# Reordering the prologue of a fused graph-attention kernel: PE warm-up, V projection, and the Q/K split and stacking steps across PE, ACT and DVE

A Trainium2 kernel in raw Bass, reviewed for correctness before it was run.

## The reference

~~~python
import numpy as np
import jax
import jax.numpy as jnp
def _softmax(x, axis=-1):
    return jax.nn.softmax(x, axis=axis)
def _gelu(x):
    return jax.nn.gelu(x, approximate=True)
def _silu(x):
    return jax.nn.silu(x)
def _sigmoid(x):
    return jax.nn.sigmoid(x)
def _layernorm(x, axis=-1, eps=1e-05):
    m = jnp.mean(x, axis=axis, keepdims=True)
    v = jnp.var(x, axis=axis, keepdims=True)
    return (x - m) / jnp.sqrt(v + eps)
def _scatter_add(tgt, idx, src, axis=0):
    return tgt.at[idx].add(src)
def _segment_sum(src, seg, n):
    return jax.ops.segment_sum(src, seg, n)
kernel_name = 'mk_adj_preln_d1_adj_r2_3db841'
def setup_inputs(seed: int=0):
    np.random.seed(seed)
    _w = jnp.asarray
    def _rec_inputs():
        import jax
        import jax.numpy as jnp
        _gk = jax.random.key(seed)
        x = -0.001547 + 1.001 * jax.random.normal(jax.random.fold_in(_gk, 1), (512, 128), jnp.float32)
        _a = jax.random.bernoulli(jax.random.fold_in(_gk, 2), 0.00390625, (512, 512))
        _a = jnp.logical_or(_a, jnp.swapaxes(_a, -1, -2))
        _a = jnp.logical_or(_a, jnp.eye(512, dtype=bool))
        adj = _a.astype(jnp.int32)
        return (x, adj)
    x, adj = _rec_inputs()
    def _L0_gnn_setup():
        import jax, jax.numpy as jnp
        import numpy as np
        BT, BN, D, H = (512, 512, 128, 8)
        DH = D // H
        key = jax.random.key(seed)
        ks = jax.random.split(key, 16)
        s = 1.0 / np.sqrt(D)
        return {'h_target': jax.random.normal(ks[0], (BT, D), jnp.float32), 'h_neigh': jax.random.normal(ks[1], (BN, D), jnp.float32), 'adjacency': jax.random.randint(ks[2], (BT, BN), 0, 2, jnp.int32), 'edge_types': jax.random.randint(ks[3], (BT, BN), 0, 2, jnp.int32), 'Wq': jax.random.normal(ks[4], (D, D), jnp.float32) * s, 'bq': jnp.zeros((D,), jnp.float32), 'Wk': jax.random.normal(ks[5], (D, D), jnp.float32) * s, 'bk': jnp.zeros((D,), jnp.float32), 'Wv': jax.random.normal(ks[6], (D, D), jnp.float32) * s, 'bv': jnp.zeros((D,), jnp.float32), 'Wo': jax.random.normal(ks[7], (D, D), jnp.float32) * s, 'bo': jnp.zeros((D,), jnp.float32), 'E': jax.random.normal(ks[8], (2, D), jnp.float32)}
    _L0_gnn_all = _L0_gnn_setup()
    _L0_gnn_in = {k: v for k, v in _L0_gnn_all.items() if k in ('h_neigh', 'Wq', 'bq', 'Wk', 'bk', 'Wv', 'bv', 'Wo', 'bo', 'E')}
    del _L0_gnn_all
    return {'x': x, 'adj': adj, 'L0_gnn_h_neigh': _L0_gnn_in['h_neigh'], 'L0_gnn_Wq': _L0_gnn_in['Wq'], 'L0_gnn_bq': _L0_gnn_in['bq'], 'L0_gnn_Wk': _L0_gnn_in['Wk'], 'L0_gnn_bk': _L0_gnn_in['bk'], 'L0_gnn_Wv': _L0_gnn_in['Wv'], 'L0_gnn_bv': _L0_gnn_in['bv'], 'L0_gnn_Wo': _L0_gnn_in['Wo'], 'L0_gnn_bo': _L0_gnn_in['bo'], 'L0_gnn_E': _L0_gnn_in['E']}
def reference(x, adj, L0_gnn_h_neigh, L0_gnn_Wq, L0_gnn_bq, L0_gnn_Wk, L0_gnn_bk, L0_gnn_Wv, L0_gnn_bv, L0_gnn_Wo, L0_gnn_bo, L0_gnn_E):
    import jax
    import jax.numpy as jnp
    def _L0_gnn_ref(h_target, h_neigh, adjacency, edge_types, Wq, bq, Wk, bk, Wv, bv, Wo, bo, E):
        import jax, jax.numpy as jnp
        import numpy as np
        BT, BN, D, H = (512, 512, 128, 8)
        DH = D // H
        Bt, d = h_target.shape
        Bn = h_neigh.shape[0]
        msg = h_neigh[None, :, :] + E[edge_types]
        q = (h_target @ Wq.T + bq).reshape(Bt, H, DH)
        k = (msg @ Wk.T + bk).reshape(Bt, Bn, H, DH)
        v = (msg @ Wv.T + bv).reshape(Bt, Bn, H, DH)
        scores = jnp.einsum('bhd,bnhd->bhn', q, k) / np.sqrt(DH).astype(np.float32)
        mask = adjacency[:, None, :] == 0
        scores = jnp.where(mask, jnp.float32(-1000000000.0), scores)
        attn = jax.nn.softmax(scores, axis=-1)
        attn = jnp.where(mask, jnp.float32(0.0), attn)
        out = jnp.einsum('bhn,bnhd->bhd', attn, v).reshape(Bt, d)
        return out @ Wo.T + bo
    h = jnp.maximum(_layernorm(x, axis=-1), 0.0)
    x = x + _L0_gnn_ref(h, L0_gnn_h_neigh, adj, adj, L0_gnn_Wq, L0_gnn_bq, L0_gnn_Wk, L0_gnn_bk, L0_gnn_Wv, L0_gnn_bv, L0_gnn_Wo, L0_gnn_bo, L0_gnn_E)
    return x
_drawn_inputs = setup_inputs
def setup_inputs(seed=0):
    import zlib
    import numpy as np
    out = dict(_drawn_inputs(seed))
    spreads = {'L0_gnn_bq': (0.0, 0.368),
     'L0_gnn_bk': (0.0, 0.8),
     'L0_gnn_bv': (0.0, 0.1),
     'L0_gnn_bo': (0.0, 0.1)}
    factors = {}
    for name, (base, spread) in spreads.items():
        noise = np.random.default_rng([zlib.crc32(name.encode()), seed]).standard_normal(out[name].shape)
        drawn = base * np.exp(spread * noise) if base else spread * noise
        out[name] = jnp.asarray(drawn.astype(out[name].dtype))
    for name, factor in factors.items():
        out[name] = (out[name] * factor).astype(out[name].dtype)
    return out
~~~

## The kernel before

This version passed the check below.

~~~python
from contextlib import ExitStack
import concourse.bass as bass
from concourse import mybir
B, N, D, H = 512, 512, 128, 8
DH = D // H
P = 128
BT, NT = B // P, N // P
PARTS = 3
Q_SLOTS = (0, 1, 2, 0, 1, 0)
K_SLOTS = (2, 1, 0, 1, 0, 0)
Q_PLACES = (0, 1, 2)
K_PLACES = (2, 1, 0)
SLOT_RUNS = ((0, 3), (3, 2), (5, 1))
PICKED = 2
PAIR_ROWS = DH * len(Q_SLOTS)
MAX_ROWS = 2
STACK = PAIR_ROWS + MAX_ROWS
G = 2
HG = H // G
CT = P // HG
MASKED = -(2.0**30)
FLOOR = -(2.0**29)
TINY = 1e-30
EPS = 1e-5
A_BANKS = (0, 1)
A_AHEAD = 6
B_BANKS = (2, 3, 4)
ACC_BANK, MAX_BANK, MISC_BANK = 5, 6, 7
PV_AT = HG * NT + 1
K_BANK, Q_BANKS, HT_BANK, WARM_BANK, V_BANK = 0, (2, 5), 3, 6, 7
PICK_BANKS = {"k": (4, 6), "q": (1, 3)}
POOL_TILE = 3
HALVES = 2
HB, HT_TILES = B // HALVES, BT // HALVES
TAIL_ACC, TAIL_SUMS, TAIL_SPREAD, TAIL_OUT = (5, 0), (1, 6), (7, 2), (3, 4)
WARM_UP = 7
KEEP_WARM = 1
DVE_MASKED = H * NT - A_AHEAD
def gnn_kernel(nc, x_in, adj_b, adj_n, pack_k, pack_w, bias_rows, out):
    f32, bf16, i32 = mybir.dt.float32, mybir.dt.bfloat16, mybir.dt.int32
    ACT = mybir.ActivationFunctionType
    ALU = mybir.AluOpType
    ctx = ExitStack()
    with ctx:
        def sb(name, shape, dt=f32):
            return ctx.enter_context(nc.sbuf_tensor(name, shape, dt))
        def sem(name):
            return ctx.enter_context(nc.semaphore(name))
        part_dram = {
            "q": nc.dram_tensor("q_parts_dram", (PARTS, D, B), bf16, kind="Internal").ap(),
            "k": nc.dram_tensor("k_parts_dram", (PARTS, D, N), bf16, kind="Internal").ap(),
        }
        xt = sb("xt", [P, BT, D])
        xn = sb("xn", [P, BT, D])
        stats = sb("stats", [P, BT, 6])
        mean_var = sb("mean_var", [P, BT, 2])
        std = sb("std", [P, BT])
        rstd = sb("rstd", [P, BT])
        eps = sb("eps", [P, 1])
        warm = sb("warm", [P, 1])
        warm2 = sb("warm2", [P, 1])
        hT = sb("hT", [P, B])
        pk = sb("pk", [P, N + D + 4])
        hnT, wkT = pk[:, 0:N], pk[:, N:N + D]
        bq_col, bk_col, e1_col = (pk[:, N + D + i:N + D + i + 1] for i in range(3))
        pw = sb("pw", [P, 4 * D])
        wqT, wvT = pw[:, 0:D], pw[:, D:2 * D]
        brow = sb("brow", [P, 2 * D])
        bv_row, bo_row = brow[:, 0:D], brow[:, D:2 * D]
        msgT = sb("msgT", [P, N])
        parts = {"q": sb("q_parts", [P, PARTS, B], bf16), "k": sb("k_parts", [P, PARTS, N], bf16)}
        QS = sb("QS", [P, H, B], bf16)
        KS = sb("KS", [P, H, N], bf16)
        adj_b_sb = sb("adj_b_sb", [P, BT * N], i32)
        adj_n_sb = sb("adj_n_sb", [P, NT * B], i32)
        mask_b = sb("mask_b", [P, BT, N], bf16)
        mask_n = sb("mask_n", [P, NT, B], bf16)
        V = sb("V", [P, NT, H, CT])
        masked_scores = sb("masked_scores", [P, len(A_BANKS), N], bf16)
        masked_n = sb("masked_n", [P, H * NT - DVE_MASKED, B])
        row_max = sb("row_max", [P, H, BT])
        neg_max = sb("neg_max", [P, H, BT, MAX_ROWS], bf16)
        prob = sb("prob", [P, H, NT, B])
        ident = sb("ident", [P, P])
        ident16 = sb("ident16", [P, P], bf16)
        minus16 = sb("minus16", [P, P], bf16)
        warm_up = sb("warm_up", [P, 512], bf16)
        pick = {"q": sb("q_pick", [P, PARTS, PICKED, PAIR_ROWS], bf16),
                "k": sb("k_pick", [P, PARTS, PICKED, PAIR_ROWS], bf16)}
        pick_sum = sb("pick_sum", [P, HG])
        U = sb("U", [P, G, B])
        sums = sb("sums", [P, G, BT * HG])
        recip = sb("recip", [P, G, BT * HG])
        recip_rows = sb("recip_rows", [P, G, BT * P])
        ctxT = sb("ctxT", [P, G, B])
        resid = sb("resid", [P, BT, D])
        partial = sb("partial", [P, BT, D])
        y = sb("y", [P, BT, D])
        ps = ctx.enter_context(nc.psum_tensor("ps", [P, 8, 512], f32))
        x_loaded, pk_loaded, pw_loaded, rows_loaded = (
            sem("x_loaded"), sem("pk_loaded"), sem("pw_loaded"), sem("rows_loaded"))
        adj_b_loaded, adj_n_loaded = sem("adj_b_loaded"), sem("adj_n_loaded")
        part_written = {"q": sem("q_part_written"), "k": sem("k_part_written")}
        stacked = {"q": sem("q_stacked"), "k": sem("k_stacked")}
        stored = [sem(f"stored{i}") for i in range(HALVES)]
        eps_set, idents_zero, idents_ready, pick_ready, ones_ready = (
            sem("eps_set"), sem("idents_zero"), sem("idents_ready"), sem("pick_ready"), sem("ones_ready"))
        msg_ready, stats_ready, mean_ready, std_ready, rstd_ready, xn_ready = (
            sem("msg_ready"), sem("stats_ready"), sem("mean_ready"), sem("std_ready"), sem("rstd_ready"),
            sem("xn_ready"))
        xT_ready, hT_ready = sem("xT_ready"), sem("hT_ready")
        projected = {"q": sem("q_projected"), "k": sem("k_projected")}
        part_ready = {"q": sem("q_part_ready"), "k": sem("k_part_ready")}
        q_half_ready = sem("q_half_ready")
        part_taken = {"q": sem("q_part_taken"), "q_half": sem("q_half_taken"), "k": sem("k_part_taken")}
        picked = {"q": sem("q_picked"), "k": sem("k_picked")}
        pick_placed = {"q": sem("q_pick_placed"), "k": sem("k_pick_placed")}
        warm_set, picks_zero, picks_set = sem("warm_set"), sem("picks_zero"), sem("picks_set")
        v_projected, v_ready = sem("v_projected"), sem("v_ready")
        mask_b_ready, mask_n_ready, mask_n_pool_ready = (
            sem("mask_b_ready"), sem("mask_n_ready"), sem("mask_n_pool_ready"))
        masked_ready = sem("masked_ready")
        scores_b, max_found, high_ready, max_split, max_turned, max_placed = (
            sem("scores_b"), sem("max_found"), sem("high_ready"), sem("max_split"), sem("max_turned"),
            sem("max_placed"))
        scores_n, exp_done, pv_done, u_ready = sem("scores_n"), sem("exp_done"), sem("pv_done"), sem("u_ready")
        sums_turned, sums_safe, recip_ready, recip_repeated, recip_spread, ctx_ready = (
            sem("sums_turned"), sem("sums_safe"), sem("recip_ready"), sem("recip_repeated"), sem("recip_spread"),
            sem("ctx_ready"))
        out_projected, resid_ready, partial_ready, y_ready = (
            sem("out_projected"), sem("resid_ready"), sem("partial_ready"), sem("y_ready"))
        block = ctx.enter_context(nc.Block())
        @block.sync
        def _(sp):
            sp.dma_start(xt[:, :, :], x_in).then_inc(x_loaded, 16)
            sp.dma_start(pw[:, :], pack_w).then_inc(pw_loaded, 16)
            for name, stack, slots, places in (("k", KS, K_SLOTS, K_PLACES), ("q", QS, Q_SLOTS, Q_PLACES)):
                sp.wait_ge(part_ready[name], PARTS)
                if name == "q":
                    sp.wait_ge(q_half_ready, PARTS)
                sp.dma_start(part_dram[name].rearrange("s f b -> f s b"), parts[name][:, :, :]).then_inc(
                    part_written[name], 16)
                sp.wait_ge(part_written[name], 16)
                rows = part_dram[name].rearrange("s (d h) b -> (s d) h b", h=H)
                for slot, length in SLOT_RUNS:
                    place = places[slots[slot]]
                    sp.dma_start(stack[DH * slot:DH * (slot + length), PICKED:H, :],
                                 rows[DH * place:DH * (place + length), PICKED:H, :]).then_inc(stacked[name], 16)
            sp.wait_ge(y_ready, 1)
            sp.dma_start(out[:, 0:HT_TILES * D], y[:, 0:HT_TILES, :]).then_inc(stored[0], 16)
            sp.wait_ge(stored[0], 16)
        @block.gpsimd
        def _(pool):
            nc.gpsimd.memset(eps[:, :], EPS).then_inc(eps_set, 1)
            nc.gpsimd.memset(ident[:, :], 0.0)
            nc.gpsimd.memset(ident16[:, :], 0.0)
            nc.gpsimd.memset(minus16[:, :], 0.0)
            nc.gpsimd.memset(pick_sum[:, :], 0.0).then_inc(idents_zero, 1)
            pool.wait_ge(idents_zero, 1)
            for m, value in ((ident16, 1.0), (ident, 1.0), (minus16, -1.0)):
                nc.gpsimd.affine_select(out=m[:, :], in_=m[:, :], compare_op=ALU.not_equal, fill=value, base=0,
                                        pattern=[[-1, P]], channel_multiplier=1).then_inc(idents_ready, 1)
            nc.gpsimd.affine_select(out=pick_sum[:, :], in_=pick_sum[:, :], compare_op=ALU.not_equal, fill=1.0,
                                    base=-DH, pattern=[[-CT, HG]], channel_multiplier=1).then_inc(pick_ready, 1)
            nc.gpsimd.memset(V[:, :, :, :], 1.0).then_inc(ones_ready, 1)
            pool.wait_ge(ones_ready, 1)
            nc.gpsimd.memset(KS[PAIR_ROWS:STACK, :, :], 1.0).then_inc(ones_ready, 1)
            pool.wait_ge(ones_ready, 2)
            pool.wait_ge(x_loaded, 16)
            pool.wait_ge(rows_loaded, 16)
            nc.gpsimd.tensor_tensor(resid[:, :, :], xt[:, :, :],
                                    bo_row.rearrange("p (t c) -> p t c", t=1).to_broadcast([P, BT, D]),
                                    ALU.add).then_inc(resid_ready, 1)
            pool.wait_ge(adj_b_loaded, 16)
            pool.wait_ge(resid_ready, 1)
            nc.gpsimd.tensor_scalar(mask_b[:, POOL_TILE, :], adj_b_sb[:, POOL_TILE * N:BT * N], 0.0, MASKED,
                                    ALU.is_equal, ALU.mult).then_inc(mask_b_ready, 1)
            pool.wait_ge(adj_n_loaded, 16)
            for t in (POOL_TILE - 1, POOL_TILE):
                nc.gpsimd.tensor_scalar(mask_n[:, t, :], adj_n_sb[:, t * B:(t + 1) * B], 0.0, MASKED,
                                        ALU.is_equal, ALU.mult).then_inc(mask_n_pool_ready, 1)
        @block.scalar
        def _(act):
            act.dma_start(pk[:, :], pack_k).then_inc(pk_loaded, 16)
            act.dma_start(brow[:, :], bias_rows.to_broadcast([P, 2 * D])).then_inc(rows_loaded, 16)
            act.dma_start(adj_b_sb[:, :], adj_b).then_inc(adj_b_loaded, 16)
            act.dma_start(adj_n_sb[:, :], adj_n).then_inc(adj_n_loaded, 16)
            act.wait_ge(eps_set, 1)
            nc.scalar.activation(warm[:, :], eps[:, :], ACT.Sqrt)
            def take_part(name, bank, bias, place, n, width):
                if n == 0:
                    act.wait_ge(projected[name], 1)
                else:
                    act.wait_ge(part_taken[name], n)
                nc.scalar.activation(parts[name][:, place, 0:width], ps[:, bank, 0:width], ACT.Identity,
                                     bias=bias).then_inc(part_ready[name], 1)
            def place_stack(name, stack, h):
                act.wait_ge(picked[name], h + 1)
                nc.scalar.activation(stack[0:PAIR_ROWS, h, :], ps[0:PAIR_ROWS, PICK_BANKS[name][h], :],
                                     ACT.Copy).then_inc(pick_placed[name], 1)
            act.wait_ge(mean_ready, 1)
            nc.scalar.activation(std[:, :], mean_var[:, :, 1], ACT.Sqrt, bias=eps[:, :]).then_inc(std_ready, 1)
            for n in range(PARTS):
                take_part("k", K_BANK, bk_col, K_PLACES[n], n, N)
            place_stack("k", KS, 0)
            for n in range(PARTS):
                take_part("q", Q_BANKS[0], bq_col, Q_PLACES[n], n, HB)
            place_stack("q", QS, 0)
            place_stack("q", QS, 1)
            nc.scalar.activation(warm2[:, :], eps[:, :], ACT.Exp)
            def place_max(h):
                act.wait_ge(max_turned, h + 1)
                nc.scalar.activation(QS[PAIR_ROWS:STACK, h, :], ps[PAIR_ROWS:STACK, MAX_BANK, :],
                                     ACT.Copy).then_inc(max_placed, 1)
            place_max(0)
            for h in range(H):
                for t in range(NT):
                    k = h * NT + t
                    if k < DVE_MASKED:
                        act.wait_ge(scores_n, k + 1)
                        scores = ps[:, B_BANKS[k % len(B_BANKS)], :]
                    else:
                        act.wait_ge(masked_ready, k + 1 - DVE_MASKED)
                        scores = masked_n[:, k - DVE_MASKED, :]
                    nc.scalar.activation(prob[:, h, t, :], scores, ACT.Exp, scale=DH ** -0.5).then_inc(exp_done, 1)
                    if t == 2 and h + 1 < H:
                        place_max(h + 1)
                    if k == PV_AT + 2 * NT - 1:
                        act.wait_ge(pv_done, 1)
                        nc.scalar.activation(U[:, 0, :], ps[:, ACC_BANK, :], ACT.Copy).then_inc(u_ready, 1)
            for i in range(HALVES):
                act.wait_ge(pv_done, 2 + i)
                nc.scalar.activation(U[:, 1, i * HB:(i + 1) * HB], ps[:, TAIL_ACC[i], 0:HB], ACT.Copy).then_inc(
                    u_ready, 1)
            act.wait_ge(y_ready, 2)
            act.dma_start(out[:, HT_TILES * D:BT * D], y[:, HT_TILES:BT, :]).then_inc(stored[1], 16)
            act.wait_ge(stored[1], 16)
        @block.vector
        def _(dve):
            nc.vector.memset(warm_up[:, :], 1.0).then_inc(warm_set, 1)
            nc.vector.memset(pick["q"][:, :, :, :], 0.0).then_inc(picks_zero, 1)
            nc.vector.memset(pick["k"][:, :, :, :], 0.0).then_inc(picks_zero, 1)
            dve.wait_ge(picks_zero, 2)
            dve.wait_ge(idents_ready, 1)
            by_head = ident16[:, :].rearrange("p (d h) -> p h d", h=H)
            for name, slots in (("q", Q_SLOTS), ("k", K_SLOTS)):
                for slot in range(len(slots)):
                    last = nc.vector.tensor_copy(
                        pick[name][:, slots[slot], :, DH * slot:DH * (slot + 1)], by_head[:, 0:PICKED, :])
            last.then_inc(picks_set, 1)
            dve.wait_ge(x_loaded, 16)
            for t in range(BT):
                last = nc.vector.bn_stats(stats[:, t, :], xt[:, t, :])
            last.then_inc(stats_ready, 1)
            dve.wait_ge(stats_ready, 1)
            for t in range(BT):
                last = nc.vector.bn_aggr(mean_var[:, t, :], stats[:, t, :])
            last.then_inc(mean_ready, 1)
            dve.wait_ge(pk_loaded, 16)
            nc.vector.tensor_scalar(msgT[:, :], hnT, e1_col, None, ALU.add).then_inc(msg_ready, 1)
            dve.wait_ge(std_ready, 1)
            nc.vector.reciprocal(rstd[:, :], std[:, :]).then_inc(rstd_ready, 1)
            dve.wait_ge(mean_ready, 1)
            dve.wait_ge(rstd_ready, 1)
            for t in range(BT):
                nc.vector.tensor_scalar(xn[:, t, :], xt[:, t, :], mean_var[:, t, 0:1], rstd[:, t:t + 1],
                                        ALU.subtract, ALU.mult).then_inc(xn_ready, 1)
            dve.wait_ge(xT_ready, 1)
            nc.vector.tensor_scalar(hT[:, :], ps[:, HT_BANK, :], 0.0, None, ALU.max).then_inc(hT_ready, 1)
            dve.wait_ge(adj_b_loaded, 16)
            nc.vector.tensor_scalar(mask_b[:, 0:POOL_TILE, :],
                                    adj_b_sb[:, 0:POOL_TILE * N].rearrange("p (t n) -> p t n", n=N), 0.0, MASKED,
                                    ALU.is_equal, ALU.mult).then_inc(mask_b_ready, 1)
            def place_v(t):
                nc.vector.tensor_tensor(
                    V[:, t, :, 0:DH], ps[:, V_BANK, t * D:(t + 1) * D].rearrange("p (h d) -> p h d", h=H),
                    bv_row.rearrange("p (h d) -> p h d", h=H), ALU.add).then_inc(v_ready, 1)
            dve.wait_ge(v_projected, 1)
            dve.wait_ge(ones_ready, 1)
            dve.wait_ge(rows_loaded, 16)
            for n in range(PARTS):
                if n == 0:
                    dve.wait_ge(projected["q"], 2)
                else:
                    dve.wait_ge(part_taken["q_half"], n)
                nc.vector.tensor_scalar(parts["q"][:, Q_PLACES[n], HB:B], ps[:, Q_BANKS[1], 0:HB], bq_col, None,
                                        ALU.add).then_inc(q_half_ready, 1)
                place_v(n)
            place_v(NT - 1)
            dve.wait_ge(picked["k"], PICKED)
            nc.vector.tensor_copy(KS[0:PAIR_ROWS, 1, :], ps[0:PAIR_ROWS, PICK_BANKS["k"][1], :]).then_inc(
                pick_placed["k"], 1)
            dve.wait_ge(adj_n_loaded, 16)
            nc.vector.tensor_scalar(mask_n[:, 0:POOL_TILE - 1, :],
                                    adj_n_sb[:, 0:(POOL_TILE - 1) * B].rearrange("p (t b) -> p t b", b=B), 0.0,
                                    MASKED, ALU.is_equal, ALU.mult).then_inc(mask_n_ready, 1)
            dve.wait_ge(mask_b_ready, 2)
            for h in range(H):
                for t in range(BT):
                    k = h * BT + t
                    dve.wait_ge(scores_b, k + 1)
                    nc.vector.tensor_tensor_reduce(
                        out=masked_scores[:, k % len(A_BANKS), :], in0=ps[:, A_BANKS[k % len(A_BANKS)], :], in1=mask_b[:, t, :],
                        scale=1.0, scalar=FLOOR, op0=ALU.add, op1=ALU.max,
                        accum_out=row_max[:, h, t:t + 1]).then_inc(max_found, 1)
                dve.wait_ge(max_found, (h + 1) * BT)
                nc.vector.tensor_scalar(neg_max[:, h, :, 0], row_max[:, h, :], -1.0, None,
                                        ALU.mult).then_inc(high_ready, 1)
                dve.wait_ge(high_ready, h + 1)
                nc.vector.scalar_tensor_tensor(out=neg_max[:, h, :, 1], in0=row_max[:, h, :], scalar=-1.0,
                                               in1=neg_max[:, h, :, 0], op0=ALU.mult,
                                               op1=ALU.subtract).then_inc(max_split, 1)
            def invert_sums(step, bank, g, first, tiles):
                at = slice(first * HG, (first + tiles) * HG)
                dve.wait_ge(sums_turned, step + 1)
                nc.vector.tensor_scalar(sums[:, g, at], ps[:, bank, at], TINY, None, ALU.max).then_inc(sums_safe, 1)
                dve.wait_ge(sums_safe, step + 1)
                nc.vector.reciprocal(recip[:, g, at], sums[:, g, at]).then_inc(recip_ready, 1)
                dve.wait_ge(recip_ready, step + 1)
                nc.vector.tensor_copy(
                    recip_rows[:, g, first * P:(first + tiles) * P].rearrange("p (j c) -> p j c", c=CT),
                    recip[:, g, at].rearrange("p (j c) -> p j c", c=1).to_broadcast([P, tiles * HG, CT]),
                ).then_inc(recip_repeated, 1)
            def normalise(step, bank, g, first, tiles):
                at = slice(first * P, (first + tiles) * P)
                dve.wait_ge(recip_spread, step + 1)
                nc.vector.tensor_tensor(ctxT[:, g, at], ps[:, bank, at], U[:, g, at], ALU.mult).then_inc(ctx_ready, 1)
            def mask_scores(k):
                dve.wait_ge(scores_n, k + 1)
                nc.vector.tensor_tensor(masked_n[:, k - DVE_MASKED, :], ps[:, B_BANKS[k % len(B_BANKS)], :],
                                        mask_n[:, k % NT, :], ALU.add).then_inc(masked_ready, 1)
            mask_scores(DVE_MASKED)
            mask_scores(DVE_MASKED + 1)
            invert_sums(0, MISC_BANK, 0, 0, BT)
            mask_scores(DVE_MASKED + 2)
            mask_scores(DVE_MASKED + 3)
            normalise(0, MISC_BANK, 0, 0, BT)
            mask_scores(DVE_MASKED + 4)
            mask_scores(DVE_MASKED + 5)
            dve.wait_ge(out_projected, 1)
            dve.wait_ge(resid_ready, 1)
            nc.vector.tensor_tensor(partial[:, :, :], ps[:, MISC_BANK, :].rearrange("p (t c) -> p t c", t=BT),
                                    resid[:, :, :], ALU.add).then_inc(partial_ready, 1)
            for i in range(HALVES):
                invert_sums(1 + i, TAIL_SUMS[i], 1, i * HT_TILES, HT_TILES)
            for i in range(HALVES):
                normalise(1 + i, TAIL_SPREAD[i], 1, i * HT_TILES, HT_TILES)
            dve.wait_ge(partial_ready, 1)
            for i in range(HALVES):
                tiles = slice(i * HT_TILES, (i + 1) * HT_TILES)
                dve.wait_ge(out_projected, 2 + i)
                nc.vector.tensor_tensor(y[:, tiles, :],
                                        ps[:, TAIL_OUT[i], :].rearrange("p (t c) -> p t c", t=BT)[:, tiles, :],
                                        partial[:, tiles, :], ALU.add).then_inc(y_ready, 1)
        @block.tensor
        def _(pe):
            pe.wait_ge(warm_set, 1)
            pe.wait_ge(idents_ready, 1)
            for _ in range(WARM_UP):
                nc.tensor.matmul(ps[:, WARM_BANK, :], ident16[:, :], warm_up[:, :], start=True, stop=True)
            pe.wait_ge(idents_ready, 3)
            def take_away(name, bank, part, ready, n):
                pe.wait_ge(ready, n + 1)
                nc.tensor.matmul(bank, minus16[:, :], part, start=False, stop=n == PARTS - 2,
                                 skip_group_check=True).then_inc(part_taken[name], 1)
            def take_away_k(n):
                take_away("k", ps[:, K_BANK, :], parts["k"][:, K_PLACES[n], :], part_ready["k"], n)
            def pick_heads(name, places, h, n):
                last = nc.tensor.matmul(ps[0:PAIR_ROWS, PICK_BANKS[name][h], :], pick[name][:, n, h, :],
                                        parts[name][:, places[n], :], start=n == 0, stop=n == PARTS - 1)
                if n == PARTS - 1:
                    last.then_inc(picked[name], 1)
            pe.wait_ge(msg_ready, 1)
            nc.tensor.matmul(ps[:, K_BANK, :], wkT, msgT[:, :], start=True, stop=False,
                             skip_group_check=True).then_inc(projected["k"], 1)
            for t in range(BT):
                pe.wait_ge(xn_ready, t + 1)
                last = nc.tensor.transpose(ps[:, HT_BANK, t * P:(t + 1) * P], xn[:, t, :], ident[:, :])
            last.then_inc(xT_ready, 1)
            take_away_k(0)
            pe.wait_ge(pw_loaded, 16)
            pe.wait_ge(hT_ready, 1)
            for i in range(HALVES):
                nc.tensor.matmul(ps[:, Q_BANKS[i], 0:HB], wqT, hT[:, i * HB:(i + 1) * HB], start=True, stop=False,
                                 skip_group_check=True).then_inc(projected["q"], 1)
            take_away_k(1)
            for t in range(NT):
                last = nc.tensor.matmul(ps[:, V_BANK, t * D:(t + 1) * D], msgT[:, t * P:(t + 1) * P], wvT,
                                        start=True, stop=True)
            last.then_inc(v_projected, 1)
            pe.wait_ge(picks_set, 1)
            def take_away_q(n):
                take_away("q", ps[:, Q_BANKS[0], 0:HB], parts["q"][:, Q_PLACES[n], 0:HB], part_ready["q"], n)
                take_away("q_half", ps[:, Q_BANKS[1], 0:HB], parts["q"][:, Q_PLACES[n], HB:B], q_half_ready, n)
            pe.wait_ge(part_ready["k"], PARTS)
            for n in range(PARTS):
                pick_heads("k", K_PLACES, 0, n)
            take_away_q(0)
            take_away_q(1)
            for n in range(PARTS):
                pick_heads("k", K_PLACES, 1, n)
            pe.wait_ge(part_ready["q"], PARTS)
            pe.wait_ge(q_half_ready, PARTS)
            for h in range(PICKED):
                for n in range(PARTS):
                    pick_heads("q", Q_PLACES, h, n)
            def score_by_target(h, t):
                k = h * BT + t
                if k >= len(A_BANKS):
                    pe.wait_ge(max_found, k + 1 - len(A_BANKS))
                nc.tensor.matmul(ps[:, A_BANKS[k % len(A_BANKS)], :], QS[0:PAIR_ROWS, h, t * P:(t + 1) * P],
                                 KS[0:PAIR_ROWS, h, :], start=True, stop=True).then_inc(scores_b, 1)
            def turn_max(h):
                pe.wait_ge(max_split, h + 1)
                if h >= 1:
                    pe.wait_ge(max_placed, h)
                for t in range(BT):
                    last = nc.tensor.matmul(ps[PAIR_ROWS:STACK, MAX_BANK, t * P:(t + 1) * P], neg_max[:, h, t, :],
                                            ident16[:, :], start=True, stop=True)
                last.then_inc(max_turned, 1)
            def score_by_neighbour(h, t):
                k = h * NT + t
                bank = ps[:, B_BANKS[k % len(B_BANKS)], :]
                before = k - len(B_BANKS)
                if before >= DVE_MASKED:
                    pe.wait_ge(masked_ready, before + 1 - DVE_MASKED)
                elif before >= 0:
                    pe.wait_ge(exp_done, before + 1)
                if k < DVE_MASKED:
                    if k == 0:
                        pe.wait_ge(mask_n_ready, 1)
                    if k in (POOL_TILE - 1, POOL_TILE):
                        pe.wait_ge(mask_n_pool_ready, k + 2 - POOL_TILE)
                    nc.tensor.matmul(bank, ident16[:, :], mask_n[:, t, :], start=True, stop=False)
                if t == 0:
                    pe.wait_ge(max_placed, h + 1)
                nc.tensor.matmul(bank, KS[0:STACK, h, t * P:(t + 1) * P], QS[0:STACK, h, :], start=k >= DVE_MASKED,
                                 stop=True).then_inc(scores_n, 1)
            def first_product_with_v(t):
                pe.wait_ge(exp_done, (HG - 1) * NT + t + 1)
                for j in range(HG):
                    last = nc.tensor.matmul(ps[j * CT:(j + 1) * CT, ACC_BANK, :], V[:, t, j, :], prob[:, j, t, :],
                                            start=t == 0, stop=t == NT - 1, tile_position=(0, j * CT))
                if t == NT - 1:
                    last.then_inc(pv_done, 1)
            def last_product_with_v(t):
                pe.wait_ge(exp_done, (H - 1) * NT + t + 1)
                for i in range(HALVES):
                    for j in range(HG):
                        last = nc.tensor.matmul(ps[j * CT:(j + 1) * CT, TAIL_ACC[i], 0:HB], V[:, t, HG + j, :],
                                                prob[:, HG + j, t, i * HB:(i + 1) * HB], start=t == 0,
                                                stop=t == NT - 1, tile_position=(0, j * CT))
                    if t == NT - 1:
                        last.then_inc(pv_done, 1)
            def turn_sums(step, bank, g, first, tiles):
                pe.wait_ge(u_ready, step + 1)
                for t in range(first, first + tiles):
                    last = nc.tensor.matmul(ps[:, bank, t * HG:(t + 1) * HG], U[:, g, t * P:(t + 1) * P],
                                            pick_sum[:, :], start=True, stop=True)
                last.then_inc(sums_turned, 1)
            def spread_recip(step, bank, g, first, tiles):
                pe.wait_ge(recip_repeated, step + 1)
                for t in range(first, first + tiles):
                    last = nc.tensor.matmul(ps[:, bank, t * P:(t + 1) * P], recip_rows[:, g, t * P:(t + 1) * P],
                                            ident[:, :], start=True, stop=True)
                last.then_inc(recip_spread, 1)
            def project_out(step, bank, g, first, tiles):
                pe.wait_ge(ctx_ready, step + 1)
                for t in range(first, first + tiles):
                    last = nc.tensor.matmul(ps[:, bank, t * D:(t + 1) * D], ctxT[:, g, t * P:(t + 1) * P],
                                            pw[:, (2 + g) * D:(3 + g) * D], start=True, stop=True)
                last.then_inc(out_projected, 1)
            pe.wait_ge(pick_placed["k"], 1)
            pe.wait_ge(pick_placed["q"], 1)
            for k in range(A_AHEAD):
                if k == BT:
                    pe.wait_ge(pick_placed["k"], PICKED)
                    pe.wait_ge(pick_placed["q"], PICKED)
                score_by_target(k // BT, k % BT)
                if k == BT:
                    turn_max(0)
                for _ in range(KEEP_WARM):
                    nc.tensor.matmul(ps[:, ACC_BANK, :], ident16[:, :], warm_up[:, :], start=True, stop=True)
            pe.wait_ge(ones_ready, 2)
            pe.wait_ge(pick_ready, 1)
            pe.wait_ge(v_ready, NT)
            for k in range(H * NT):
                if k + A_AHEAD == PICKED * BT:
                    pe.wait_ge(stacked["k"], 16 * len(SLOT_RUNS))
                    pe.wait_ge(stacked["q"], 16 * len(SLOT_RUNS))
                if k + A_AHEAD < H * BT:
                    score_by_target((k + A_AHEAD) // BT, (k + A_AHEAD) % BT)
                score_by_neighbour(k // NT, k % NT)
                if k % NT == 2 and k // NT + 1 < H:
                    turn_max(k // NT + 1)
                if k - PV_AT in range(0, 2 * NT, 2):
                    first_product_with_v((k - PV_AT) // 2)
                if k == PV_AT + 2 * NT + 1:
                    turn_sums(0, MISC_BANK, 0, 0, BT)
                if k == PV_AT + 2 * NT + 3:
                    spread_recip(0, MISC_BANK, 0, 0, BT)
                if k == PV_AT + 2 * NT + 5:
                    project_out(0, MISC_BANK, 0, 0, BT)
            pe.wait_ge(u_ready, 1)
            pe.wait_ge(max_found, H * BT)
            for t in range(NT):
                last_product_with_v(t)
            pe.wait_ge(max_placed, H)
            pe.wait_ge(partial_ready, 1)
            pe.wait_ge(exp_done, H * NT)
            for i in range(HALVES):
                turn_sums(1 + i, TAIL_SUMS[i], 1, i * HT_TILES, HT_TILES)
            for i in range(HALVES):
                spread_recip(1 + i, TAIL_SPREAD[i], 1, i * HT_TILES, HT_TILES)
            for i in range(HALVES):
                project_out(1 + i, TAIL_OUT[i], 1, i * HT_TILES, HT_TILES)
def kernel(x, adj, L0_gnn_h_neigh, L0_gnn_Wq, L0_gnn_bq, L0_gnn_Wk, L0_gnn_bk, L0_gnn_Wv, L0_gnn_bv, L0_gnn_Wo,
           L0_gnn_bo, L0_gnn_E):
    import numpy as np
    import concourse.bacc as bacc
    from concourse.bass_utils import run_bass_kernel_spmd
    x, adj, hn = np.asarray(x), np.asarray(adj), np.asarray(L0_gnn_h_neigh)
    Wq, Wk, Wv, Wo = (np.asarray(w) for w in (L0_gnn_Wq, L0_gnn_Wk, L0_gnn_Wv, L0_gnn_Wo))
    bq, bk, bv, bo = (np.asarray(b) for b in (L0_gnn_bq, L0_gnn_bk, L0_gnn_bv, L0_gnn_bo))
    E = np.asarray(L0_gnn_E)
    def by_dim(w):
        return w.reshape(H, DH, -1).transpose(1, 0, 2).reshape(D, -1)
    wo = np.zeros((G, HG, CT, D), Wo.dtype)
    wo[:, :, :DH] = Wo.T.reshape(G, HG, DH, D)
    cols = [by_dim(bq), by_dim(bk), E[1][:, None], np.zeros((D, 1), E.dtype)]
    arrays = {
        "x_dram": x.reshape(P, BT * D),
        "adj_b_dram": adj.reshape(P, BT * N),
        "adj_n_dram": adj.reshape(P, BT, NT, P).transpose(3, 2, 1, 0).reshape(P, NT * B),
        "pack_k_dram": np.concatenate([hn.T, by_dim(Wk).T, *cols], axis=1),
        "pack_w_dram": np.concatenate([by_dim(Wq).T, Wv.T, *wo.reshape(G, P, D)], axis=1),
        "bias_rows_dram": np.concatenate([bv, bo])[None],
    }
    arrays = {n: np.ascontiguousarray(a) for n, a in arrays.items()}
    nc = bacc.Bacc("TRN2", target_bir_lowering=False, num_devices=1)
    args = [nc.dram_tensor(n, a.shape, mybir.dt.from_np(a.dtype), kind="ExternalInput").ap() for n, a in arrays.items()]
    out = nc.dram_tensor("out_dram", (P, BT * D), mybir.dt.float32, kind="ExternalOutput").ap()
    gnn_kernel(nc, *args, out)
    r = run_bass_kernel_spmd(nc, [arrays], core_ids=[0])
    return r.results[0]["out_dram"].reshape(B, D)
~~~

## The change

The change tightens the prologue so that the tensor engine idles less before the score loop. Warm-up no longer waits for the identity matrix: it multiplies the constant `warm_up` tile by itself and runs nine times. The V projection is split into two pairs of tiles that fill the gaps while ACT extracts the K parts, and DVE places the last V tile before the Q halves arrive. The first Q part is taken before K head 0 is stacked, and the picking of K head 1 is slotted between the two Q subtractions.

~~~diff
--- before.py
+++ after.py
@@ -32,9 +32,9 @@
 POOL_TILE = 3
 HALVES = 2
 HB, HT_TILES = B // HALVES, BT // HALVES
 TAIL_ACC, TAIL_SUMS, TAIL_SPREAD, TAIL_OUT = (5, 0), (1, 6), (7, 2), (3, 4)
-WARM_UP = 7
+WARM_UP = 9
 KEEP_WARM = 1
 DVE_MASKED = H * NT - A_AHEAD
 def gnn_kernel(nc, x_in, adj_b, adj_n, pack_k, pack_w, bias_rows, out):
     f32, bf16, i32 = mybir.dt.float32, mybir.dt.bfloat16, mybir.dt.int32
@@ -201,11 +201,12 @@
             act.wait_ge(mean_ready, 1)
             nc.scalar.activation(std[:, :], mean_var[:, :, 1], ACT.Sqrt, bias=eps[:, :]).then_inc(std_ready, 1)
             for n in range(PARTS):
                 take_part("k", K_BANK, bk_col, K_PLACES[n], n, N)
-            place_stack("k", KS, 0)
             for n in range(PARTS):
                 take_part("q", Q_BANKS[0], bq_col, Q_PLACES[n], n, HB)
+                if n == 0:
+                    place_stack("k", KS, 0)
             place_stack("q", QS, 0)
             place_stack("q", QS, 1)
             nc.scalar.activation(warm2[:, :], eps[:, :], ACT.Exp)
             def place_max(h):
@@ -274,20 +275,20 @@
             def place_v(t):
                 nc.vector.tensor_tensor(
                     V[:, t, :, 0:DH], ps[:, V_BANK, t * D:(t + 1) * D].rearrange("p (h d) -> p h d", h=H),
                     bv_row.rearrange("p (h d) -> p h d", h=H), ALU.add).then_inc(v_ready, 1)
-            dve.wait_ge(v_projected, 1)
+            dve.wait_ge(v_projected, 2)
             dve.wait_ge(ones_ready, 1)
             dve.wait_ge(rows_loaded, 16)
+            place_v(NT - 1)
             for n in range(PARTS):
                 if n == 0:
                     dve.wait_ge(projected["q"], 2)
                 else:
                     dve.wait_ge(part_taken["q_half"], n)
                 nc.vector.tensor_scalar(parts["q"][:, Q_PLACES[n], HB:B], ps[:, Q_BANKS[1], 0:HB], bq_col, None,
                                         ALU.add).then_inc(q_half_ready, 1)
                 place_v(n)
-            place_v(NT - 1)
             dve.wait_ge(picked["k"], PICKED)
             nc.vector.tensor_copy(KS[0:PAIR_ROWS, 1, :], ps[0:PAIR_ROWS, PICK_BANKS["k"][1], :]).then_inc(
                 pick_placed["k"], 1)
             dve.wait_ge(adj_n_loaded, 16)
@@ -354,11 +355,10 @@
                                         partial[:, tiles, :], ALU.add).then_inc(y_ready, 1)
         @block.tensor
         def _(pe):
             pe.wait_ge(warm_set, 1)
-            pe.wait_ge(idents_ready, 1)
             for _ in range(WARM_UP):
-                nc.tensor.matmul(ps[:, WARM_BANK, :], ident16[:, :], warm_up[:, :], start=True, stop=True)
+                nc.tensor.matmul(ps[:, WARM_BANK, :], warm_up[:, 0:P], warm_up[:, :], start=True, stop=True)
             pe.wait_ge(idents_ready, 3)
             def take_away(name, bank, part, ready, n):
                 pe.wait_ge(ready, n + 1)
                 nc.tensor.matmul(bank, minus16[:, :], part, start=False, stop=n == PARTS - 2,
@@ -376,30 +376,33 @@
             for t in range(BT):
                 pe.wait_ge(xn_ready, t + 1)
                 last = nc.tensor.transpose(ps[:, HT_BANK, t * P:(t + 1) * P], xn[:, t, :], ident[:, :])
             last.then_inc(xT_ready, 1)
+            pe.wait_ge(pw_loaded, 16)
+            def project_v(tiles):
+                for t in tiles:
+                    last = nc.tensor.matmul(ps[:, V_BANK, t * D:(t + 1) * D], msgT[:, t * P:(t + 1) * P], wvT,
+                                            start=True, stop=True)
+                last.then_inc(v_projected, 1)
+            project_v((0, 1))
             take_away_k(0)
-            pe.wait_ge(pw_loaded, 16)
+            project_v((2, 3))
+            take_away_k(1)
             pe.wait_ge(hT_ready, 1)
             for i in range(HALVES):
                 nc.tensor.matmul(ps[:, Q_BANKS[i], 0:HB], wqT, hT[:, i * HB:(i + 1) * HB], start=True, stop=False,
                                  skip_group_check=True).then_inc(projected["q"], 1)
-            take_away_k(1)
-            for t in range(NT):
-                last = nc.tensor.matmul(ps[:, V_BANK, t * D:(t + 1) * D], msgT[:, t * P:(t + 1) * P], wvT,
-                                        start=True, stop=True)
-            last.then_inc(v_projected, 1)
             pe.wait_ge(picks_set, 1)
             def take_away_q(n):
                 take_away("q", ps[:, Q_BANKS[0], 0:HB], parts["q"][:, Q_PLACES[n], 0:HB], part_ready["q"], n)
                 take_away("q_half", ps[:, Q_BANKS[1], 0:HB], parts["q"][:, Q_PLACES[n], HB:B], q_half_ready, n)
             pe.wait_ge(part_ready["k"], PARTS)
             for n in range(PARTS):
                 pick_heads("k", K_PLACES, 0, n)
             take_away_q(0)
-            take_away_q(1)
             for n in range(PARTS):
                 pick_heads("k", K_PLACES, 1, n)
+            take_away_q(1)
             pe.wait_ge(part_ready["q"], PARTS)
             pe.wait_ge(q_half_ready, PARTS)
             for h in range(PICKED):
                 for n in range(PARTS):
~~~

## The check

The check is the build for the chip, then a run in the instruction-level simulator with its race detector on. The run must end, and the outputs must be finite and agree with the reference within bounds. The ways it can end:

A. it passes
B. a data race: two accesses to the same memory (SBUF, PSUM or DRAM) that nothing orders, a PSUM bank conflict among them
C. a semaphore race: a wait that different increments can meet, or an increment or clear that is not ordered with a wait and can change what the wait sees
D. deadlock or hang: instructions wait on each other for ever, whether the build finds the cycle, the simulator stops, or the run times out
E. NaN or inf turns up in an output or on the way
F. wrong values: finite, but they differ from the reference by more than the check allows
G. a read of memory that was never written or still holds another tile's data, or an access out of bounds
H. the build refuses the kernel: no space, an operand or instruction that the hardware rules do not allow, or a check of the builder such as low-precision accumulation
I. the chip stops the program with an error

## The review, before the run

The riskiest place is `pick_placed["k"]`, which two engines increment: ACT in `place_stack("k", KS, 0)` and DVE after its copy into `KS[0:PAIR_ROWS, 1, :]`. PE waits for 1 and later for `PICKED`. If DVE could increment first, and PE did not already know of either increment, the wait for 1 would be ambiguous.

In the old order, `take_away_q(0)` needed a Q part that ACT produced after stacking K head 0, and that ordered the two increments. Now Q part 0 comes before the stacking, and `pick_heads("k", K_PLACES, 1, n)` comes before `take_away_q(1)`. So `picked["k"]` can reach 2 before ACT has stacked head 0.

DVE's copy, however, follows its whole Q-half loop. Trip n = 2 of that loop waits for `part_taken["q_half"]` to reach 2, which only `take_away_q(1)` gives. On PE that call first waits for `part_ready["q"]` to reach 2. ACT's Q part 1 gives that, and it now follows `place_stack("k", KS, 0)` on ACT. The chain is ACT stack, ACT Q part 1, PE subtraction, DVE part 2, DVE copy. The increments stay ordered, and the wait for 1 always means ACT's. PE has also passed `pe.wait_ge(part_ready["q"], PARTS)` by then.

Deadlock, traced by engine:
- PE: K projection, transposes, V(0,1), K subtraction 0, V(2,3), K subtraction 1, Q projections, K head 0, Q subtraction 0, K head 1, Q subtraction 1, Q heads.
- ACT: K parts 0 to 2, Q part 0 (needs `projected["q"]` 1), K stack 0 (needs `picked["k"]` 1), Q parts 1 and 2. K head 0 needs only the three K parts and `picks_set`, so nothing waits backward.
- DVE: `v_projected` 2 needs K part 1 from ACT, which follows `std_ready`; DVE has supplied `mean_ready` by then. PE's later `hT_ready` wait is met by DVE before it waits on `v_projected`.

Counts:
- `v_projected` gets one increment per `project_v` call, two in all, and DVE waits for 2. All four tiles are therefore finished before `place_v(NT - 1)`.
- `v_ready` still gets four increments (tiles 3, 0, 1, 2) against `pe.wait_ge(v_ready, NT)`.
- `part_taken` and `q_half_ready` are unchanged.

PSUM banks:
- Bank 7: PE writes V before DVE reads it. The next PE write there is `turn_sums`, after the `v_ready` wait.
- Bank 0: K stays open while V is projected, but `start=True` on V clears written-bits in bank 7 only, by the Trainium skill's PSUM page. The K partial sum survives.
- Banks 2 and 5: Q stays open while K head 1 accumulates in bank 6, which is separate.
- Bank 6: warm-up and `pick_heads("k", ..., 1)` are both PE writes in order. The first pick has `start=True`, so the warm-up values of 128 are overwritten in the `PAIR_ROWS` rows that it writes.
- Bank 4: ACT reads it later than before. PE's next write there is `score_by_neighbour` at k = 2, after `pe.wait_ge(pick_placed["k"], 1)`.
- Bank 3: DVE's `hT` read overlaps only PE writes in banks 0 and 7. Q head 1 reuses the bank after `hT_ready`.

Operands:
- Warm-up reads only `warm_up`, covered by `warm_set`. `warm_up[:, 0:P]` is a full 128×128 bf16 stationary operand, and the product is finite.
- `ident`, `ident16` and `minus16` are first read on PE after `idents_ready` reaches 3.
- `wvT` is read after the moved `pw_loaded` wait, and `msgT` after `msg_ready`.
- `V[..., 0:DH]` is written after `ones_ready` 1 and `rows_loaded`, both still ahead of the moved `place_v(NT - 1)`.

Numerics: every product and subtraction that feeds the output has the same operands in the same accumulation order per bank. Among these, only the interleaving differs.

The place that deserves the least trust is the shared `pick_placed["k"]`, whose ordering now rests on the third trip of DVE's Q-half loop.

Chances: A 92%, B 2%, C 3%, D 1%, E 0.3%, F 0.7%, G 0.3%, H 0.5%, I 0.2%.

Forecast: A

## The result

The version passed the check.

## Which parts matter

Each of these was run through the same check:

- the change without its part at lines 358 to 360 (from `pe.wait_ge(idents_ready, 1)`) of the kernel before: passed the check
- the change without its part at lines 380 to 381 (from `take_away_k(0)`) of the kernel before: deadlocked ("DeadlockException: Deadlock detected! / simulate(): machine quiescent with 37 timeline(s) still parked — deadlock: /   core 0 I-118: parked on SemWait { wait: SyncWait { sync_type: semaphore, id: 132, ant_name: Some("k_part_taken"), wait_mode: sem_ge_imm, wait_value: Some(2), wait_reg: None }, receive_overhead_ns: 8 }")
- the change without its part at lines 386 to 402 (from `take_away_k(1)`) of the kernel before: failed with a data race ("PsumBankConflict: PSUM bank conflict (core 0): PE WRITE(ps) and the earlier DVE READ(ps) both use PSUM bank 7, partitions 0-31, and nothing orders them: the earlier instruction is DVE instruction #32 and engine PE is only synchronized with DVE instructions through #30. Two engines may not access one 2048-byte PSUM bank within the same 32-partition quadrant at the same time, reads included and whether or not their bytes overlap (here partitions 0-127 on DVE and 0-127 on PE): the bank is one single-ported RAM per partition and the hardware does not arbitra")

## Why

**The shared semaphore `pick_placed["k"]`.** ACT increments it in `place_stack("k", KS, 0)` and DVE increments it after copying into `KS[0:PAIR_ROWS, 1, :]`. PE waits for 1, then for `PICKED`. After the change `picked["k"]` can reach 2 before ACT has stacked head 0, because Q part 0 now precedes the stacking on ACT and `pick_heads("k", K_PLACES, 1, n)` now precedes `take_away_q(1)` on PE.

The increments stay ordered through this chain:
- ACT stacks head 0 after Q part 0 and before Q part 1.
- PE's `take_away_q(1)` waits for `part_ready["q"]` to reach 2, which Q part 1 gives.
- DVE's trip n = 2 waits for `part_taken["q_half"]` to reach 2, and DVE's copy comes after that loop.

The condition `if n == 0:` is the last trip that keeps this chain. At n = 1, Q part 1 would precede the stacking and DVE could increment first. PE's data would still be covered by ACT's later increments. This variant was not run.

**Deadlock.** ACT waits for `picked["k"]` to reach 1 between Q part 0 and Q part 1. On PE, `pick_heads("k", K_PLACES, 0, n)` stands before `take_away_q(0)` and needs only the K parts and the picks, so it never waits on a later ACT step. If it stood after `take_away_q(1)`, PE would wait there for Q part 1 while ACT, one step earlier, waited for that pick (not run).

**PSUM bank 7.** The V projection is now two calls with one increment each, and DVE waits with `dve.wait_ge(v_projected, 2)` before `place_v(NT - 1)`. PE next writes the bank in `turn_sums`, after `pe.wait_ge(v_ready, NT)`. A wait left at 1 would let DVE read tile 3 while PE could still be writing it (not run).

The run without lines 386 to 402 shows how this bank fails. Both the new `project_v` calls and the old V loop then execute, and `take_away_k(1)` is doubled too. DVE passes its wait after the new calls, and the old loop writes bank 7 again with nothing holding it back. Counting DVE's compute instructions from one, #30 is the `hT` write and #32 is `place_v(NT - 1)`. The message says PE is synchronised only through #30, which matches PE's `hT_ready` wait.

**K partial sums in bank 0.** V matmuls with `start=True` now run between the K projection and its last subtraction. They touch bank 7 only. The Trainium skill's PSUM page limits the clearing of written-bits to the bank of the output, so bank 0 keeps accumulating.

**Count of `part_taken["k"]`.** ACT's trip n = 2 waits for 2, which needs both `take_away_k` calls. In the run without lines 380 to 381 the old call is deleted and the new one absent, so only one remains. ACT parks on `k_part_taken` at 2. PE, further along its own stream, waits for `part_ready["k"]` to reach 3, which that same ACT trip would give.

**Warm-up.** It reads only `warm_up`, covered by `warm_set`. PE first reads the identities after `pe.wait_ge(idents_ready, 3)`. The run that kept the old warm-up wait and operands also passed, so passing the check does not depend on this part.

**Not settled.** The two failing runs split moved calls into missing or doubled ones. They do not test the ACT reordering, DVE's earlier `place_v(NT - 1)` or the move of `take_away_q(1)` alone. Taken one by one, those rest on reading the code; the whole change, with all of them in it, passed. No run shows whether the new order is faster.

## On a chip

A pass leaves open whether nine warm-up matmuls and the filled gaps actually keep the tensor engine at full clock. The Trainium skill's TensorE page describes a free-running activity window whose phase varies from run to run; no chip run or timing is shown.

## The review in hindsight

The review was right. The deciding step was the chain "ACT stack, ACT Q part 1, PE subtraction, DVE part 2, DVE copy", which replaced the ordering that the old code took from `take_away_q(0)`. It saw that `picked["k"]` alone no longer gives that order and then found the wait that does.

Two of its smaller checks line up with the failing runs. The `v_projected` count of two and the next PE write to bank 7 are what the doubled V loop violated. The unchanged `part_taken` count is what the missing `take_away_k(1)` violated. The shared semaphore, which it trusted least, raised no error in the passing run, but no partial run isolated its ordering. One slip changed nothing: by its own numbering from 0, `v_projected` reaching 2 needs K part 0 from ACT, not K part 1, because `project_v((2, 3))` stands before `take_away_k(1)`.

## What to carry to other kernels

When calls move along an in-order engine stream, check that each one appears exactly once in the new order, and recount its increments against every wait: one lost `take_away_k(1)` deadlocked, and a V projection issued twice raced with DVE's read of its bank. When one signal is split in two and both parts write the same bank and quadrant, raise the consumer's wait to the full count before it reads any part of them, unless something else orders the second part against that read. PSUM conflicts go by bank and quadrant, so a repeated write that nothing orders against another engine's access there can conflict whether or not the bytes overlap.
